# A change to a kernel

A Trainium2 kernel in raw Bass. Each change is traced through the code before it is run; then its result is given, and at the end why.

## The inputs

From the reference program:

~~~python
kernel_name = 'mk_seq_preln_d2_jaxref_r8_2e0dbc'
~~~

The reference program's inputs, by name, type and shape:

~~~text
L0_attn_x: float32 [4, 1024, 128]
L0_attn_Wq: float32 [128, 128]
L0_attn_bq: float32 [128]
L0_attn_Wk: float32 [128, 128]
L0_attn_bk: float32 [128]
L0_attn_Wv: float32 [128, 128]
L0_attn_bv: float32 [128]
L0_attn_Wo: float32 [128, 128]
L0_attn_bo: float32 [128]
L0_ffn_Wr: float32 [128, 8]
L0_ffn_br: float32 [8]
L0_ffn_W1: float32 [8, 128, 128]
L0_ffn_b1: float32 [8, 128]
L0_ffn_W2: float32 [8, 128, 128]
L0_ffn_b2: float32 [8, 128]
L1_attn_Wq: float32 [128, 128]
L1_attn_Wk: float32 [128, 128]
L1_ffn_weight: float32 [128, 128]
L1_ffn_disha: float32 [64, 128]
~~~

## The kernel

This version passes the check below. Parts that the changes do not touch are left out, as marked.

~~~python
# ... lines 1 to 3 stand in the diff
from concourse import mybir
F32 = mybir.dt.float32
BF16 = mybir.dt.bfloat16
ALU = mybir.AluOpType
ACT = mybir.ActivationFunctionType
AX = mybir.AxisListType
P = 128
B, S, D = 4, 1024, 128
H, HD = 16, 8
E, CAP = 8, B * S // 8
TILES = B * S // P
CH = 4
CW = CH * P
CHUNKS = TILES // CH
EPS = 1e-5
GH = 4
NG = B * H // GH
KB = S // P
QC = S // CW
NPROD = 6
# ... lines 24 to 26 left out
AROWS = NPROD * HD + BIASROWS
SROWS = AROWS + MAXROWS
FILL = -3.0e38
BIG = -1.0e30
def bf16_bits(a):
    return (np.ascontiguousarray(a, np.float32).view(np.uint32) >> 16).astype(np.uint16)
def top(a):
    return (np.ascontiguousarray(a, np.float32).view(np.uint32) & np.uint32(0xFFFF0000)).view(np.float32)
def constants():
    pos = np.arange(S) - S // 2
    slopes = np.power(np.float32(2.0 ** (-8.0 / H)), np.arange(1, H + 1, dtype=np.float32)).astype(np.float32)
# ... lines 38 to 40 left out
    krows = np.ones((BIASROWS + MAXROWS, S), np.float32)
    qrows = np.zeros((2, BIASROWS, GH, QC, 2, CW), np.float32)
    for part, s in enumerate((s0, s1, s2)):
        krows[2 * part] = pos // P * P
        krows[2 * part + 1] = pos % P
# ... lines 46 to 55 stand in the diff
    for j in range(CHUNKS):
        sel[np.arange(P) % H, j, j, np.arange(P)] = 1.0
    big = np.zeros((E, E, P), np.float32)
    big[np.arange(E), np.arange(E)] = BIG
    return {
# ... lines 61 to 67 stand in the diff
        "c_same": bf16_bits(same),
        "c_less": bf16_bits(seq[:, None] < seq[None, :]),
        "c_big": bf16_bits(big.reshape(E, E * P)),
        "c_samet": (at[:, None] == at[None, :]).astype(np.float32),
        "c_rank": np.tile((E - np.arange(E)).astype(np.float32), (P, 1)),
    }
def attention_units():
    out = []
    for slot, c in enumerate(range(QC - 1, -1, -1)):
        last = CH * (c + 1)
        mixed = [kb for pair in zip(range(last // 2), range(last - 1, last // 2 - 1, -1)) for kb in pair]
        for kb in mixed:
            d = kb - CH * c
            q0 = P * max(d, 0)
            out.append((slot, c, kb, q0, CW - q0, d >= 0))
    return out
def max_units():
    out = []
    for slot, c in enumerate(range(QC - 1, -1, -1)):
        for t in range(CH * c, CH * c + CH):
            for kc in range(c + 1):
                w = min(CW, P * (t + 1) - CW * kc)
                for pairs in ([(0, 1)] if 2 * w <= CW else [(0,), (1,)]):
                    out.append((slot, t, kc, w, pairs))
    return out
UNITS = attention_units()
NU = len(UNITS)
FIRST = [min(u for u in range(NU) if UNITS[u][0] == s) for s in range(QC)]
LAST = [max(u for u in range(NU) if UNITS[u][0] == s) for s in range(QC)]
DIAG = [u for u in range(NU) if UNITS[u][5]]
MAXUNITS = max_units()
NM = len(MAXUNITS)
# ... lines 100 to 177 stand in the diff
        def sb(name, shape, dt=F32):
            return ctx.enter_context(nc.sbuf_tensor(name, shape, dt))
        def sem(name):
            return ctx.enter_context(nc.semaphore(name))
        bank2 = [ctx.enter_context(nc.psum_tensor(f"bank2_{i}", [P, 2 * CW], F32)) for i in range(2)]
        ring = ctx.enter_context(nc.psum_tensor("ring", [P, RING * CW], F32))
        sums = ctx.enter_context(nc.psum_tensor("sums", [P, CW], F32))
        half = [bank2[0][:, 0:CW], bank2[0][:, CW:2 * CW], bank2[1][:, 0:CW], bank2[1][:, CW:2 * CW]]
        b0, b1_, b2_ = (ring[:, CW * i:CW * i + CW] for i in range(RING))
        b3 = sums[:, :]
        q_dram = nc.dram_tensor("q_rows", (NG, 2, 2, NPROD, HD, S), BF16).ap()
        k_dram = nc.dram_tensor("k_rows", (NG, 2, 2, NPROD, HD, S), BF16).ap()
# ... lines 190 to 196 stand in the diff
        bvb = sb("bvb", [P, D])
        v_all = sb("v_all", [P, NG, KB, GH, HD + 1])
        x_res = sb("x_res", [P, TILES, D])
        w = dict(
            wo=sb("wo", [P, D]), bob=sb("bob", [P, D]), wr=sb("wr", [P, E]), brb=sb("brb", [P, E]), rank=sb("rank", [P, E]),
# ... lines 202 to 205 left out
        ot = sb("sums_in", [P, B, S])
# ... lines 207 to 210 left out
        def load_later_weights(queue):
            loads = [(w["wo"][H * d:H * d + H, :], Wo.rearrange("(h d) n -> d h n", d=HD)[d]) for d in range(HD)]
# ... lines 213 to 225 left out
        NLATER = HD + 15 + D // disha.shape[0] + 1
        def load_sums(sp, b):
            groups = slice(b * H // GH, (b + 1) * H // GH)
            sp.dma_start(ot[:, b, :], o_dram[groups, :, 0:HD].rearrange("g i r s -> r (g i) s")).then_inc(o_in[b], 16)
            sp.dma_start(den[:, b, :],
                         o_dram[groups, :, HD].rearrange("g i (j q) -> (g i) j q", q=P)).then_inc(o_in[b], 16)
# ... lines 232 to 235 left out
        scale = 1.0 / float(np.sqrt(np.float32(HD)))
# ... lines 237 to 240 left out
        NBUF = H // GH
        q_op = asb("q_operand", [P, NBUF, QC, 2, CW], BF16)
        k_op = asb("k_operand", [P, NBUF, 2, S], BF16)
# ... lines 244 to 246 left out
        NLOAD = 2 * (QC + 1)
# ... lines 248 to 250 left out
        def load_operands(sp, n):
            buf = n % NBUF
            for h in range(2):
                rows = slice(64 * h, 64 * h + HD * NPROD)
                for c in range(QC):
                    sp.dma_start(q_op[rows, buf, c, :, :],
                                 q_dram[n, h, :, :, :, CW * c:CW * c + CW].rearrange("j p d s -> (p d) j s")).then_inc(op_in[buf], 16)
                sp.dma_start(k_op[rows, buf, :, :],
                             k_dram[n, h].rearrange("j p d s -> (p d) j s")).then_inc(op_in[buf], 16)
        pre = ExitStack()
        with pre:
# ... lines 262 to 270 left out
            xt = tsb("xt0", [P, 2, CW])
            full = tsb("qk_full", [P, 2, 2, CW])
            rest = tsb("qk_rest", [P, 2, 2, CW])
            parts = tsb("qk_parts", [P, DEEP, 2, 3, S], BF16)
# ... lines 275 to 287 left out
            psV = [half[2], half[3]]
            block = pre.enter_context(nc.Block())
            @block.sync
            def _(sp):
                for b in range(B):
# ... lines 293 to 299 stand in the diff
                                 consts["c_qrows"].bitcast(BF16)[h]).then_inc(const_in, 16)
                    sp.dma_start(k_op[64 * h + HD * NPROD:64 * h + SROWS, :, :, :].rearrange("r n p s -> r (n p) s"),
                                 consts["c_krows"].bitcast(BF16).unsqueeze(1)
                                 .to_broadcast([BIASROWS + MAXROWS, 2 * NBUF, S])).then_inc(const_in, 16)
                for s in range(B):
                    sp.dma_start(x_res[32 * s:32 * s + 32, :, :],
                                 x[s].rearrange("(u t) d -> t u d", t=32)).then_inc(xres_in, 16)
                for k in range(CHUNKS):
                    b, c = k // QC, k % QC
                    groups = slice(4 * b, 4 * b + 4)
                    to = slice(CW * c, CW * c + CW)
                    sp.wait_ge(parts_ready, 2 * (k + 1))
                    sp.wait_ge(mid_ready, 2 * (k + 1))
                    sp.wait_ge(hi_ready, 2 * (k + 1))
                    for z, (rows, part) in enumerate(((q_dram, Q_PART), (k_dram, K_PART))):
                        for p in range(NPROD):
                            sp.dma_start(rows[groups, :, :, p, :, to].rearrange("g h j d s -> (g h j) d s"),
                                         parts[:, b % DEEP, z, part[p], to]).then_inc(parts_out[b], 16)
                    if k == QC - 1:
                        sp.wait_ge(parts_out[0], 16 * NSTORE)
                        load_operands(sp, 0)
                        load_operands(sp, 1)
            @block.gpsimd
            def _(pool):
                nc.gpsimd.memset(half_pow[:, :], -0.5).then_inc(half_ready, 1)
                nc.gpsimd.memset(v_all[:, :, :, :, HD:HD + 1], 1.0).then_inc(ones_ready, 1)
# ... lines 326 to 331 left out
                for k in range(CHUNKS):
                    if k % 2 == 0 and k // 2 + 2 < B:
                        power(k // 2 + 2)
                    for z in range(2):
                        pool.wait_ge(mid_ready, 2 * k + z + 1)
                        to = slice(CW * (k % 2), CW * (k % 2) + CW)
# ... lines 338 to 340 left out
            def _(dve):
# ... lines 342 to 355 left out
                def scales(b):
# ... lines 357 to 360 left out
                    link(nc.vector.scalar_tensor_tensor(r, nt[:, 1, :], 1.5, r, ALU.add, ALU.mult))
                    nc.vector.scalar_tensor_tensor(nm[:, b, :], mv[:, b, :, 0], -1.0, r,
                                                   ALU.mult, ALU.mult).then_inc(moments_ready, 1)
                def norm_rows(k):
                    b = k // 2
                    dve.wait_ge(moments_ready, b + 1)
                    for u in range(CH * k, CH * k + CH):
                        last = nc.vector.tensor_scalar(xn[:, u, :], xn[:, u, :], rs[:, b, u % KB:u % KB + 1],
                                                       nm[:, b, u % KB:u % KB + 1], ALU.mult, ALU.add)
                    last.then_inc(xn_ready, 1)
                def cut(k):
                    for z in range(2):
# ... lines 373 to 377 left out
                        to = slice(CW * (k % 2), CW * (k % 2) + CW)
# ... lines 379 to 383 left out
                    for i in range(CH):
                        t = CH * k + i
                        dst = v_all[:, 4 * (t // KB):4 * (t // KB) + 4, t % KB, :, 0:HD]
                        last = nc.vector.tensor_tensor(
                            dst, psV[k % 2][:, P * i:P * i + P].rearrange("p (g i d) -> p g i d", g=4, i=GH),
                            bvb[:, :].rearrange("p (g i d) -> p g i d", g=4, i=GH), ALU.add)
# ... lines 390 to 404 left out
            def _(pe):
                pe.wait_ge(w_in, 16 * NW)
                def turn(k):
# ... lines 408 to 427 left out
                turn(0)
                for k in range(CHUNKS):
                    if k + 1 < CHUNKS:
                        turn(k + 1)
                    project(k)
            @block.scalar
            def _(act):
# ... lines 435 to 460 left out
                for k in range(CHUNKS):
# ... lines 462 to 466 left out
                    for z, ps in enumerate((psQ, psK)):
# ... lines 468 to 472 left out
                        to = slice(CW * (k % 2), CW * (k % 2) + CW)
                        sc = scale if z == 0 else 1.0
                        nc.scalar.activation(full[:, k % 2, z, :], ps[k % 2], ACT.Identity, bias=bsc[:, z:z + 1], scale=sc)
                        nc.scalar.activation(parts[:, k // 2 % DEEP, z, 0, to], ps[k % 2], ACT.Identity,
                                             bias=bsc[:, z:z + 1], scale=sc).then_inc(hi_ready, 1)
        with att:
            neg_max = asb("neg_max", [P, 2, QC, 2, 2, 2, CH])
            low_max = asb("low_max", [P, 2, 2, 2 * CH])
            mparts = asb("max_parts", [P, QC, 2, MAXROWS, 2 * CH], BF16)
            NROW = 2 * MAXROWS * 2 * CH
            mrows = asb("max_rows_sb", [NROW, QC, P], BF16)
            osum = asb("osum", [P, QC, CW])
            probs = asb("probs", [P, 3, 2, 2, CW])
            m_in = [sem(f"m_in{j}") for j in range(QC)]
            o_out = [sem(f"o_out{j}") for j in range(QC)]
            a_fill, a_read, ring_fill, ring_read = (sem(n) for n in ("a_fill", "a_read", "ring_fill", "ring_read"))
            cut_chain, cut_ready, low_ready = sem("cut_chain"), sem("cut_ready"), sem("low_ready")
            o_clear, masked, pv_done, o_ready = (sem(n) for n in ("o_clear", "masked", "pv_done", "o_ready"))
            NMIN = 2 * MAXROWS
            psA = [t[:, :].rearrange("p (h f) -> p h f", h=2) for t in bank2]
# ... lines 493 to 505 stand in the diff
                            dst = q_op[64 * h + AROWS + m:64 * h + AROWS + m + 1, n % NBUF, c, :, :]
                            sp.dma_start(dst.rearrange("o p (t q) -> o (p t) q", q=P),
                                         mrows[r:r + 2 * CH, slot, :]).then_inc(m_in[slot], 16)
# ... lines 509 to 536 stand in the diff
            @block.tensor
            def _(pe):
                pe.wait_ge(v_ready, CHUNKS)
                pe.wait_ge(hi_ready, 2 * CHUNKS)
                pe.wait_ge(const_in, 16 * NCONST)
                def max_scores(n, k):
                    slot, t, kc, w, pairs = MAXUNITS[k]
                    buf = n % NBUF
                    if k == 0:
                        pe.wait_ge(op_in[buf], 16 * NLOAD * (n // NBUF + 1))
                    if n * NM + k >= 2:
# ... lines 548 to 565 stand in the diff
                    if free:
                        pe.wait_ge(ring_read, free)
                    pe.wait_ge(cut_ready, n * QC + slot + 1)
# ... lines 569 to 576 stand in the diff
                    if u in FIRST:
                        pe.wait_ge(m_in[slot], 16 * NMIN * (n + 1))
                    if free:
                        pe.wait_ge(ring_read, free)
                    for bank, (h, pairs) in enumerate(heads, bank0):
                        rows = slice(64 * h, 64 * h + SROWS)
                        for j, p in enumerate(pairs):
                            guard = diag and 2.0 ** (-8.0 / H * (GH * (n % NBUF) + 2 * h + p + 1)) * (P - 1) > 40
                            last = nc.tensor.matmul(psS[:, bank, w * j:w * j + w],
# ... lines 586 to 596 stand in the diff
                    pe.wait_ge(ring_read, EXPS_END[n, u])
                    if diag:
                        pe.wait_ge(masked, n * len(DIAG) + DIAG.index(u) + 1)
                    if n == 0 and u == 0:
                        pe.wait_ge(o_clear, 1)
                    if u in FIRST and n * QC + slot > 0:
                        pe.wait_ge(o_ready, n * QC + slot)
                    for i in range(GH):
                        last = nc.tensor.matmul(psO[32 * i:32 * i + HD + 1, q0:q0 + w], v_all[:, n, kb, i, :],
# ... lines 606 to 623 stand in the diff
                nc.vector.memset(psO, 0.0).then_inc(o_clear, 1)
                for n in range(NG):
                    if n >= 2:
                        dve.wait_ge(cut_ready, QC * (n - 1))
                    for k, (slot, t, kc, w, pairs) in enumerate(MAXUNITS):
                        dve.wait_ge(a_fill, n * NM + k + 1)
                        src = psA[(n * NM + k) % 2][:, :, 0:w * len(pairs)].rearrange("p h (j f) -> p h j f", f=w)
                        nc.vector.tensor_reduce(neg_max[:, n % 2, slot, kc, :, pairs[0]:pairs[-1] + 1, t % CH], src,
                                                AX.X, ALU.max, negate=True).then_inc(a_read, 1)
                        if k == NM_SLOT[0]:
                            dve.wait_ge(a_read, n * NM + NM_SLOT[0])
                            both = neg_max[:, n % 2, 0, :, :, :, :].rearrange("p k h j t -> p k h (j t)")
                            nc.vector.tensor_tensor(low_max[:, n % 2, :, :], both[:, 0], both[:, 1], ALU.min).then_inc(low_ready, 1)
                for b in range(B - 1):
                    dve.wait_ge(o_in[b], 32)
# ... lines 639 to 646 stand in the diff
                        act.wait_ge(pv_done, n * NU + u - 2)
                    act.wait_ge(ring_fill, turn)
                    h0, pairs = heads[0]
                    src = psS[:, bank:bank + len(heads), 0:w * len(pairs)].rearrange("p k (j f) -> p k j f", f=w)
                    dst = probs[:, u % 3, h0:h0 + len(heads), pairs[0]:pairs[-1] + 1, 0:w]
                    nc.scalar.activation(dst, src, ACT.Exp).then_inc(ring_read, 1)
                def maxima_rows(n, slot, use):
                    bank, _, turn = use
                    act.wait_ge(ring_fill, turn)
                    if n >= 1:
                        act.wait_ge(m_in[slot], 16 * NMIN * n)
                    nc.scalar.copy(mrows[:, slot, :], psS[0:NROW, bank, :].bitcast(BF16)[:, 0:P]).then_inc(ring_read, 1)
                def sums_out(n, slot):
                    act.wait_ge(pv_done, n * NU + LAST[slot] + 1)
                    if n >= 1:
# ... lines 662 to 677 stand in the diff
                def mask(n, u):
                    pool.wait_ge(ring_read, EXPS_END[n, u])
                    tri = probs[:, u % 3, :, :, 0:P].rearrange("p h j q -> p (h j) q")
                    nc.gpsimd.affine_select(out=tri, in_=tri, compare_op=ALU.is_ge, fill=0.0, base=0,
                                            pattern=[[0, GH], [1, P]], channel_multiplier=-1).then_inc(masked, 1)
                def cut_maxima(n, slot):
# ... lines 684 to 690 stand in the diff
                        pool.wait_ge(low_ready, n + 1)
                        first = low_max[:, n % 2, :, :]
                    nc.gpsimd.tensor_copy(hi, first).then_inc(cut_chain, 1)
                    links[0] += 1
                    pool.wait_ge(cut_chain, links[0])
                    nc.gpsimd.tensor_tensor(mid, first, hi, ALU.subtract).then_inc(cut_ready, 1)
                pool.wait_ge(xres_in, 16 * B)
                pool.wait_ge(bob_in, 16)
                for j in range(CHUNKS):
# ... lines 700 to 711 stand in the diff
            identb=identb), out)
def later_stages(nc, ctx, sb, sem, w, shared, out):
    x_res, ot, den, ident, half_pow, half, banks = (
        shared[k] for k in ("x_res", "ot", "den", "ident", "half_pow", "half", "banks"))
    wts_in, o_in, xb_ready, rden_ready, n_later, identb = (
        shared[k] for k in ("wts_in", "o_in", "xb_ready", "rden_ready", "n_later", "identb"))
# ... lines 718 to 723 left out
    at = sb("at", [P, 2, CH, P])
    xn2 = sb("xn2", [P, TILES, D])
    xt2 = sb("xt2", [P, 2, CW])
# ... lines 727 to 743 left out
    hott = sb("hott", [E, 2, CW])
    noth = sb("noth", [E, 2, CW], BF16)
    xg = sb("xg", [P, 2, CH, D])
    xgt = sb("xgt", [P, 2, CW])
    hid = sb("hid", [P, 3, CW])
    xe = sb("xe", [P, 2, CH, D + 4])
    xt3 = sb("xt3", [P, CW])
    ut = sb("ut", [P, CW])
# ... lines 752 to 755 left out
    xt4 = sb("xt4", [P, CW])
# ... lines 757 to 771 left out
    psRb, psProj, psT2, psLg = [half[0], half[1]], [banks[0], banks[1]], [half[2], banks[2]], half[3]
    psFold = banks[3]
    psZ = [banks[0], banks[1]]
    psY = banks[2]
    psG = banks[3]
    psT3, psU, psS = half[0], half[1], half[0]
# ... lines 778 to 782 left out
    SLOTS = {"t3": 4, "u": 5, "s": 6, "mask": 10, "mix": 11, "t4": 14, "f": 15}
    def slots():
        for n in range((CHUNKS + 1) * E + max(SLOTS.values())):
            due = [(name, (n - E - at) // E) for name, at in SLOTS.items()
                   if n >= E + at and (n - E - at) % E == 0 and (n - E - at) // E < CHUNKS]
# ... lines 788 to 790 left out
    def _(sp):
        for j in range(CHUNKS):
            sp.wait_ge(res_ready, j + 1)
            for s in range(B):
                dst = out[s].rearrange("(u t) d -> t u d", t=32)[:, CH * j:CH * j + CH, :]
                sp.dma_start(dst, res[32 * s:32 * s + 32, j % 2, :, :]).then_inc(res_out[j % 2], 16)
        for i in range(2):
            sp.wait_ge(res_out[i], 16 * B * CHUNKS // 2)
    @block.gpsimd
    def _(pool):
        for h, (a, z) in enumerate(SPANS):
            pool.wait_ge(ve2_ready, h + 1)
            c = slice(CH * a, CH * z)
# ... lines 804 to 808 left out
    def _(dve):
# ... lines 810 to 815 left out
        def norm(src, dst):
# ... lines 817 to 827 left out
            link(nc.vector.scalar_tensor_tensor(nt[:, 0, :], nt[:, 1, :], 1.5, rs[:, :], ALU.add, ALU.mult))
# ... lines 829 to 833 left out
        def divide(j):
# ... lines 835 to 837 left out
            nc.vector.tensor_tensor(at[:, j % 2, :, :].rearrange("p i (s t) -> p s i t", s=B),
                                    ot[:, :, P * j:P * j + P].rearrange("p s (i t) -> p s i t", t=32),
                                    psRb[j % 2].rearrange("p (s i t) -> p s i t", s=B, i=CH), ALU.mult).then_inc(at_ready, 1)
        def add(j):
            dve.wait_ge(proj_psum, j + 1)
            if j == 0:
                dve.wait_ge(xb_ready, CHUNKS)
            rows = x_res[:, CH * j:CH * j + CH, :]
            nc.vector.tensor_tensor(rows, rows, psProj[j % 2].rearrange("p (i d) -> p i d", i=CH), ALU.add).then_inc(x1_ready, 1)
            dve.wait_ge(x1_ready, j + 1)
            for i in range(CH):
                last = nc.vector.bn_stats(stats2[:, CH * j + i, :], x_res[:, CH * j + i, :])
            last.then_inc(stats_ready, 1)
# ... lines 851 to 857 left out
        def scales(h):
            c = slice(CH * SPANS[h][0], CH * SPANS[h][1])
# ... lines 860 to 862 left out
            link(nc.vector.scalar_tensor_tensor(rs2[:, c], nt2[:, 1, c], 1.5, rs2[:, c], ALU.add, ALU.mult))
            nc.vector.scalar_tensor_tensor(nt2[:, 2, c], mv2[:, c, 0], -1.0, rs2[:, c],
                                           ALU.mult, ALU.mult).then_inc(scales_ready, 1)
        def apply(j):
            dve.wait_ge(scales_ready, span_of[j] + 1)
            for u in range(CH * j, CH * j + CH):
                last = nc.vector.tensor_scalar(xn2[:, u, :], x_res[:, u, :], rs2[:, u:u + 1], nt2[:, 2, u:u + 1],
                                               ALU.mult, ALU.add)
            last.then_inc(xn2_by_dve, 1)
        divide(0)
        for j in range(CHUNKS):
            if j + 1 < CHUNKS:
                divide(j + 1)
            add(j)
# ... lines 877 to 892 left out
        bc = lambda a: a.unsqueeze(2).to_broadcast([P, TILES, E])
        link(nc.vector.tensor_tensor(lg[:, :, :], psLg.rearrange("p (u e) -> p u e", e=E)[:, 0:TILES, :],
                                     brb[:, :].unsqueeze(1).to_broadcast([P, TILES, E]), ALU.add))
# ... lines 896 to 899 left out
        link(nc.vector.tensor_tensor(hot[:, :, :], hot[:, :, :], rank[:, :].unsqueeze(1).to_broadcast([P, TILES, E]), ALU.mult))
# ... lines 901 to 904 left out
        link(nc.vector.tensor_reduce(col[:, 2, :], ex[:, :, :], AX.X, ALU.add))
# ... lines 906 to 925 left out
        nc.vector.tensor_tensor(wft[:, :], psFold[:, P:2 * P], dis[:, :], ALU.add).then_inc(fold_ready, 1)
# ... lines 927 to 946 left out
        for expert, due in slots():
            for name, j in due:
# ... lines 949 to 968 left out
                if name == "f":
# ... lines 970 to 972 left out
                    nc.vector.tensor_tensor(res[:, j % 2, :, :], x_res[:, CH * j:CH * j + CH, :],
                                            psOut.rearrange("p (i d) -> p i d", i=CH), ALU.add).then_inc(res_ready, 1)
# ... lines 975 to 980 left out
    def _(pe):
# ... lines 982 to 994 left out
        def turned(j):
            if j in BY_DVE:
                pe.wait_ge(xn2_by_dve, BY_DVE.index(j) + 1)
            else:
                pe.wait_ge(xn2_by_act, BY_ACT.index(j) + 1)
# ... lines 1000 to 1118 left out
    def _(act):
# ... lines 1120 to 1164 left out
        for n, (expert, due) in enumerate(slots()):
            for name, j in due:
# ... lines 1167 to 1174 left out
                if name == "s":
                    act.wait_ge(s_psum, j + 1)
                    nc.scalar.activation(th[:, :, :].rearrange("p i t -> p (i t)"), psS, ACT.Tanh,
                                         scale=1.0 / float(np.sqrt(np.float32(D)))).then_inc(th_ready, 1)
# ... lines 1179 to 1198 left out
def kernel(**inputs):
# ... lines 1200 to 1202 left out
    arrays, args, consts = {}, [], {}
    for name in _INS:
        a = np.ascontiguousarray(inputs[name])
        arrays[f"in_{name}"] = a
        args.append(nc.dram_tensor(f"in_{name}", a.shape, mybir.dt.from_np(a.dtype), kind="ExternalInput").ap())
    for name, a in constants().items():
        arrays[name] = a
        consts[name] = nc.dram_tensor(name, a.shape, mybir.dt.from_np(a.dtype), kind="ExternalInput").ap()
# ... lines 1211 to 1213 left out
~~~

## The check

Each version is built for the chip and then run in the instruction-level simulator with its race detector on. The run must end, and the outputs must be finite and agree with the reference within bounds. A version can fail by a data race, a semaphore race, a deadlock, NaN or inf, wrong values, a read of memory that it has not written, or a refusal by the build. The simulator fills memory that was never written with NaN and refuses most reads of bytes that still belong to an earlier tile.

## Change 1, to the kernel above

~~~diff
--- before.py
+++ after.py
@@ -1,3 +1,4 @@
+from collections import deque
 from contextlib import ExitStack
 import numpy as np
 import concourse.bass as bass
@@ -46,10 +47,8 @@
         by_half = s.reshape(H // GH, 2, 2).transpose(1, 0, 2)[:, :, None, :, None]
         qrows[:, 2 * part] = by_half
         qrows[:, 2 * part + 1] = by_half
-    r, k = np.arange(P)[:, None] % 64, np.arange(P)[None, :]
-    idm = np.stack([r + 64 * a == k for a in range(2)], 1)
-    after = np.stack([np.where(k > r + 64 * a, FILL, 0.0) for a in range(2)], 1)
-    ahead = np.stack([np.where(r + 64 * a > k, FILL, 0.0) for a in range(2)], 1)
+    r, k = np.arange(P)[:, None], np.arange(P)[None, :]
+    after, ahead = np.where(k > r, FILL, 0.0), np.where(r > k, FILL, 0.0)
     seq, at = np.arange(P) // 32, np.arange(P) % 32
     same = seq[:, None] == seq[None, :]
     sel = np.zeros((H, CHUNKS, CHUNKS, P), np.float32)
@@ -61,7 +60,7 @@
         "c_qrows": bf16_bits(qrows.reshape(2, BIASROWS, GH * QC * 2 * CW)),
         "c_krows": bf16_bits(krows),
         "c_identb": bf16_bits(np.eye(P)),
-        "c_masks": bf16_bits(np.stack([idm, after, ahead], 1).reshape(P, 6 * P)),
+        "c_masks": bf16_bits(np.stack([after, ahead], 1).reshape(P, 2 * P)),
         "c_ident": np.eye(P, dtype=np.float32),
         "c_sel": sel.reshape(P, CHUNKS * P),
         "c_incl": bf16_bits(same & (at[:, None] <= at[None, :])),
@@ -100,78 +99,116 @@
 NM_SLOT = [sum(1 for m in MAXUNITS if m[0] <= slot) for slot in range(QC)]
 PAIR, NEAR, FAR, BOTH = ((0, (0,)), (1, (0,))), ((0, (1,)),), ((1, (1,)),), ((0, (0, 1)), (1, (0, 1)))
 RING = 3
+NPROBS = 3
 def exp_items(u):
-    return [("S", u, BOTH)] if 2 * UNITS[u][4] <= CW else [("S", u, PAIR), ("S", u, NEAR), ("S", u, FAR)]
-def exp_time(item):
-    _, u, heads = item
-    return 176 + 0.83 * sum(len(pairs) for _, pairs in heads) * UNITS[u][4]
+    return [(u, BOTH)] if 2 * UNITS[u][4] <= CW else [(u, PAIR), (u, NEAR), (u, FAR)]
+def exp_time(heads, w):
+    return 176 + 0.83 * sum(len(pairs) for _, pairs in heads) * w
 def max_time(k):
     slot, t, kc, w, pairs = MAXUNITS[k]
-    return 156 + 1.04 * 2 * len(pairs) * w
-def step_order(with_b, with_a):
-    b, a = [], []
-    if with_b:
-        for u in range(NU + 2):
-            b += [(item, exp_time(item)) for item in (exp_items(u) if u < NU else ())]
-            if u < NU and u in DIAG:
-                b.append((("M", u), 0))
-            if u > 1:
-                b.append((("V", u - 2), 0))
-                if u - 2 in LAST:
-                    b.append((("O", LAST.index(u - 2)), 600))
-            if u == 1:
-                b.append((("L", QC - 1), 260))
-    if with_a:
-        for k in range(NM):
-            a.append((("A", k), max_time(k)))
-            if k + 1 == NM_SLOT[0]:
-                a.append((("F", 0), 0))
-            if k == NM_SLOT[0] + 2:
-                a.append((("T", 0), 0))
-        a.append((("F", 1), 0))
-    out, done_a, done_b = [], 0.0, 0.0
-    tot_a = sum(w for _, w in a) or 1
-    tot_b = sum(w for _, w in b) or 1
-    while a or b:
-        if b and (not a or done_b / tot_b <= done_a / tot_a):
-            item, w = b.pop(0)
-            done_b += w
+    return 160 + 1.04 * 2 * len(pairs) * w
+def stream(w):
+    return max(55, w / 2.4 + 5)
+def plan():
+    SEM, DRAIN, COPY, CUT, HOP, MASK = 60, 170, 260, 500, 2600, 660
+    s_todo = deque((n, *item) for n in range(NG) for u in range(NU) for item in exp_items(u))
+    a_todo = deque((n, k) for n in range(NG) for k in range(NM))
+    v_todo = deque((n, u) for n in range(NG) for u in range(NU))
+    t_todo = deque((n, slot) for n in range(NG) for slot in range(QC))
+    parts_left = {(n, u): len(exp_items(u)) for n in range(NG) for u in range(NU)}
+    pe = act = dve = pool = 0.0
+    ring_free, a_free = [0.0] * RING, [0.0] * 2
+    head, turn, held = 0, 0, [0] * RING
+    exps_done, probs_done, pv_end, o_end, cut_end, rows_end = {}, {}, {}, {}, {}, {}
+    order, exps_end, turn_use = [], {}, {}
+    while s_todo or a_todo or v_todo or t_todo:
+        ways = []
+        if s_todo:
+            n, u, heads = s_todo[0]
+            g, slot = n * NU + u, UNITS[u][0]
+            if (n, slot) in rows_end and (g < NPROBS or g - NPROBS in pv_end):
+                if len(heads) == 2 and head == RING - 1:
+                    if heads is PAIR:
+                        first = (n, u, NEAR)
+                        s_todo.remove(first)
+                        s_todo.appendleft(first)
+                    else:
+                        s_todo.popleft()
+                        s_todo.extendleft([(n, u, heads[1:]), (n, u, heads[:1])])
+                        parts_left[n, u] += 1
+                    n, u, heads = s_todo[0]
+                banks = range(head, head + len(heads))
+                ready = max([ring_free[i] for i in banks] + [rows_end[n, slot] if u in FIRST else 0])
+                ways.append((ready, act, "S"))
+        if a_todo:
+            n, k = a_todo[0]
+            if not s_todo or n <= s_todo[0][0] + 1:
+                ways.append((a_free[(n * NM + k) % 2], dve + 600, "A"))
+        if v_todo:
+            n, u = v_todo[0]
+            if (n, u) in probs_done:
+                ready = probs_done[n, u]
+                if u in FIRST:
+                    ready = max(ready, o_end.get(n * QC + UNITS[u][0] - 1, 0))
+                ways.append((ready, act + 600, "V"))
+        if t_todo:
+            if t_todo[0] in cut_end:
+                ways.append((max(cut_end[t_todo[0]], ring_free[head]), 0, "T"))
+        start, _, kind = min((max(pe, w[0]) if max(pe, w[0]) > pe + 150 else pe, w[1], w[2]) for w in ways)
+        start = max(start, max(w[0] for w in ways if w[2] == kind))
+        if kind == "S":
+            n, u, heads = s_todo.popleft()
+            g, w = n * NU + u, UNITS[u][4]
+            banks = range(head, head + len(heads))
+            head = (head + len(heads)) % RING
+            turn += 1
+            order.append(("S", n, u, heads, (banks[0], max(held[i] for i in banks), turn)))
+            pe = start + max(len(pairs) for _, pairs in heads) * stream(w) + (60 if UNITS[u][5] else 0)
+            act = max(act, pe + DRAIN + SEM, pv_end[g - NPROBS] + SEM if g >= NPROBS else 0) + exp_time(heads, w)
+            for i in banks:
+                held[i], ring_free[i] = turn, act + SEM
+            parts_left[n, u] -= 1
+            if parts_left[n, u] == 0:
+                exps_end[n, u] = turn
+                probs_done[n, u] = act + SEM
+                if UNITS[u][5]:
+                    order.append(("M", n, u))
+                    pool = max(pool, act + SEM) + MASK
+                    probs_done[n, u] = pool + SEM
+        elif kind == "A":
+            n, k = a_todo.popleft()
+            order.append(("A", n, k))
+            slot, t, kc, w, pairs = MAXUNITS[k]
+            pe = start + len(pairs) * stream(w) + (140 if kc == t // CH else 0)
+            dve = max(dve, pe + DRAIN + SEM) + max_time(k)
+            a_free[(n * NM + k) % 2] = dve + SEM
+            if k + 1 in NM_SLOT:
+                slot = NM_SLOT.index(k + 1)
+                order.append(("F", n, slot))
+                pool = max(pool, dve + SEM) + CUT
+                cut_end[n, slot] = pool + SEM
+        elif kind == "V":
+            n, u = v_todo.popleft()
+            order.append(("V", n, u))
+            pe = start + 4 * UNITS[u][4] / 2.4 + 40
+            pv_end[n * NU + u] = pe + DRAIN
+            if u in LAST:
+                slot = LAST.index(u)
+                order.append(("O", n, slot))
+                act = max(act, pe + DRAIN + SEM) + 600
+                o_end[n * QC + slot] = act + SEM
         else:
-            item, w = a.pop(0)
-            done_a += w
-        out.append(item)
-    return out
-def ring_plan():
-    orders, use, exps_end = {}, {}, {}
-    head, turn, held = 0, 0, [0] * RING
-    for n in range(-1, NG):
-        todo = step_order(n >= 0, n + 1 < NG)
-        done = []
-        while todo:
-            item = todo.pop(0)
-            if item[0] == "S" and len(item[2]) == 2 and head == RING - 1:
-                u = item[1]
-                if item[2] is PAIR:
-                    at = todo.index(("S", u, NEAR))
-                    todo[at] = item
-                    item = ("S", u, NEAR)
-                else:
-                    todo.insert(0, ("S", u, item[2][1:]))
-                    item = ("S", u, item[2][:1])
-            if item[0] in "SLT":
-                size = len(item[2]) if item[0] == "S" else 1
-                banks = range(head, head + size)
-                head = (head + size) % RING
-                turn += 1
-                use[n, item] = (banks[0], max(held[i] for i in banks), turn)
-                for i in banks:
-                    held[i] = turn
-                if item[0] == "S":
-                    exps_end[n, item[1]] = turn
-            done.append(item)
-        orders[n] = done
-    return orders, use, exps_end
-ORDERS, USE, EXPS_END = ring_plan()
+            n, slot = t_todo.popleft()
+            turn += 1
+            order.append(("T", n, slot, (head, held[head], turn)))
+            turn_use[n, slot] = turn
+            pe = start + 60
+            act = max(act, pe + DRAIN + SEM) + COPY
+            held[head], ring_free[head] = turn, act + SEM
+            head = (head + 1) % RING
+            rows_end[n, slot] = act + HOP
+    return order, exps_end, turn_use
+ORDER, EXPS_END, TURN = plan()
 def build(nc, x, Wq, bq, Wk, bk, Wv, bv, Wo, bo, Wr, br, W1, b1, W2, b2, W1q, W1k, Wf, disha, consts, out):
     ctx = ExitStack()
     with ctx:
@@ -190,7 +227,7 @@
         o_dram = nc.dram_tensor("weighted_sums", (NG, GH, HD + 1, S), F32).ap()
         ident = sb("ident", [P, P])
         identb = sb("identb", [P, P], BF16)
-        masks = sb("masks", [P, 3, 2, P], BF16)
+        masks = sb("masks", [P, 2, P], BF16)
         half_pow = sb("half_pow", [P, TILES // 2])
         wq, wk, wv = sb("wq", [P, D]), sb("wk", [P, D]), sb("wv", [P, D])
         bqc, bkc = sb("bqc", [P, 1]), sb("bkc", [P, 1])
@@ -293,7 +330,7 @@
                     sp.dma_start(xn[:, b * KB:(b + 1) * KB, :],
                                  x[b].rearrange("(u p) d -> p u d", p=P)).then_inc(x_in[b], 16)
                 sp.dma_start(identb[:, :], consts["c_identb"].bitcast(BF16)).then_inc(const_in, 16)
-                sp.dma_start(masks[:, :, :, :].rearrange("p k a q -> p (k a q)"),
+                sp.dma_start(masks[:, :, :].rearrange("p k q -> p (k q)"),
                              consts["c_masks"].bitcast(BF16)).then_inc(const_in, 16)
                 for h in range(2):
                     sp.dma_start(q_op[64 * h + HD * NPROD:64 * h + AROWS, :, :, :, :].rearrange("r n c p f -> r (n c p f)"),
@@ -493,13 +530,11 @@
             psS = ring[:, :].rearrange("p (k f) -> p k f", k=RING)
             psO = b3
             block = att.enter_context(nc.Block())
-            def turn_step(n, slot):
-                return USE[(n - 1, ("T", slot)) if slot == 0 else (n, ("L", slot))]
             @block.sync
             def _(sp):
                 def rows_of_maxima(n, slot):
                     c = QC - 1 - slot
-                    sp.wait_ge(ring_read, turn_step(n, slot)[2])
+                    sp.wait_ge(ring_read, TURN[n, slot])
                     for h in range(2):
                         for m in range(MAXROWS):
                             r = (h * MAXROWS + m) * 2 * CH
@@ -509,28 +544,27 @@
                 for b in range(B):
                     sp.wait_ge(parts_out[b], 16 * NSTORE)
                 sp.dma_start(w["bob"][:, :], bo.partition_broadcast(P)).then_inc(bob_in, 16)
-                for n in range(-1, NG):
-                    if n >= 0 and n + 2 < NG:
-                        if n >= 2:
-                            sp.wait_ge(ring_fill, EXPS_END[n - 2, NU - 1])
-                        load_operands(sp, n + 2)
-                    if n >= 1 and n % 4 == 0:
-                        b = n // 4 - 1
-                        for slot in range(QC):
-                            sp.wait_ge(o_out[slot], 16 * GH * n)
-                        load_sums(sp, b)
-                    for item in ORDERS[n]:
-                        if item[0] == "O":
-                            slot = item[1]
-                            c = QC - 1 - slot
-                            sp.wait_ge(o_ready, n * QC + slot + 1)
-                            for i in range(GH):
-                                sp.dma_start(o_dram[n, i, :, CW * c:CW * c + CW],
-                                             osum[32 * i:32 * i + HD + 1, slot, :]).then_inc(o_out[slot], 16)
-                        elif item[0] == "T":
-                            rows_of_maxima(n + 1, item[1])
-                        elif item[0] == "L":
-                            rows_of_maxima(n, item[1])
+                begun = set()
+                for kind, n, *args in ORDER:
+                    if kind == "S" and n not in begun:
+                        begun.add(n)
+                        if n + 2 < NG:
+                            if n >= 2:
+                                sp.wait_ge(ring_fill, EXPS_END[n - 2, NU - 1])
+                            load_operands(sp, n + 2)
+                        if n >= 1 and n % 4 == 0:
+                            for slot in range(QC):
+                                sp.wait_ge(o_out[slot], 16 * GH * n)
+                            load_sums(sp, n // 4 - 1)
+                    if kind == "O":
+                        slot = args[0]
+                        c = QC - 1 - slot
+                        sp.wait_ge(o_ready, n * QC + slot + 1)
+                        for i in range(GH):
+                            sp.dma_start(o_dram[n, i, :, CW * c:CW * c + CW],
+                                         osum[32 * i:32 * i + HD + 1, slot, :]).then_inc(o_out[slot], 16)
+                    elif kind == "T":
+                        rows_of_maxima(n, args[0])
                 for slot in range(QC):
                     sp.wait_ge(o_out[slot], 16 * GH * NG)
                 load_sums(sp, B - 1)
@@ -548,18 +582,18 @@
                         pe.wait_ge(a_read, n * NM + k - 1)
                     ps = psA[(n * NM + k) % 2]
                     diag = kc == t // CH
+                    if diag:
+                        for h in range(2):
+                            ends = ps[:, h, 0:w * len(pairs)].rearrange("p (j f) -> p j f", f=w)[:, :, w - P:w]
+                            nc.tensor.matmul(ends, identb[:, :], masks[:, 0:1, :].to_broadcast([P, len(pairs), P]),
+                                             start=True, stop=False, skip_group_check=True)
                     for j, p in enumerate(pairs):
                         for h in range(2):
                             rows = slice(64 * h, 64 * h + AROWS)
                             last = nc.tensor.matmul(ps[:, h, w * j:w * j + w],
                                                     q_op[rows, buf, t // CH, p, P * (t % CH):P * (t % CH) + P],
-                                                    k_op[rows, buf, p, CW * kc:CW * kc + w], start=True, stop=not diag)
-                        if diag:
-                            for a in range(2):
-                                for h in range(2):
-                                    rows = slice(64 * h, 64 * h + 64)
-                                    last = nc.tensor.matmul(ps[:, h, w * j + w - P + 64 * a:w * j + w], masks[rows, 0, a, :],
-                                                            masks[rows, 1, a, 64 * a:P], start=False, stop=a == 1)
+                                                    k_op[rows, buf, p, CW * kc:CW * kc + w], start=not diag, stop=True,
+                                                    skip_group_check=diag)
                     last.then_inc(a_fill, 1)
                 def turn_maxima(n, slot, use):
                     bank, free, _ = use
@@ -569,8 +603,7 @@
                     nc.tensor.transpose(psS[0:NROW, bank, :].bitcast(BF16)[:, 0:P],
                                         mparts[:, slot, :, :, :].rearrange("p h m t -> p (h m t)"),
                                         identb[:, :]).then_inc(ring_fill, 1)
-                def scores(n, item, use):
-                    _, u, heads = item
+                def scores(n, u, heads, use):
                     slot, c, kb, q0, w, diag = UNITS[u]
                     buf = n % NBUF
                     bank0, free, _ = use
@@ -586,11 +619,8 @@
                                                     k_op[rows, buf, p, P * kb:P * kb + P],
                                                     q_op[rows, buf, c, p, q0:q0 + w], start=True, stop=not guard)
                             if guard:
-                                both = slice(64 * h, 64 * h + 64)
-                                nc.tensor.matmul(psS[:, bank, w * j:w * j + 64], masks[both, 0, 0, :],
-                                                 masks[both, 2, 0, 0:64], start=False, stop=False)
-                                last = nc.tensor.matmul(psS[:, bank, w * j:w * j + P], masks[both, 0, 1, :],
-                                                        masks[both, 2, 1, :], start=False, stop=True)
+                                last = nc.tensor.matmul(psS[:, bank, w * j:w * j + P], identb[:, :], masks[:, 1, :],
+                                                        start=False, stop=True)
                     last.then_inc(ring_fill, 1)
                 def weighted_sums(n, u):
                     slot, c, kb, q0, w, diag = UNITS[u]
@@ -606,18 +636,15 @@
                                                 probs[:, u % 3, i // 2, i % 2, 0:w], start=u in FIRST, stop=u in LAST,
                                                 tile_position=(0, 32 * i))
                     last.then_inc(pv_done, 1)
-                for n in range(-1, NG):
-                    for item in ORDERS[n]:
-                        if item[0] == "A":
-                            max_scores(n + 1, item[1])
-                        elif item[0] == "T":
-                            turn_maxima(n + 1, item[1], USE[n, item])
-                        elif item[0] == "L":
-                            turn_maxima(n, item[1], USE[n, item])
-                        elif item[0] == "S":
-                            scores(n, item, USE[n, item])
-                        elif item[0] == "V":
-                            weighted_sums(n, item[1])
+                for kind, n, *args in ORDER:
+                    if kind == "A":
+                        max_scores(n, *args)
+                    elif kind == "T":
+                        turn_maxima(n, *args)
+                    elif kind == "S":
+                        scores(n, *args)
+                    elif kind == "V":
+                        weighted_sums(n, *args)
             @block.vector
             def _(dve):
                 dve.wait_ge(hi_ready, 2 * CHUNKS)
@@ -639,8 +666,7 @@
                     nc.vector.reciprocal(den[:, b, :], den[:, b, :]).then_inc(rden_ready, 1)
             @block.scalar
             def _(act):
-                def exps(n, item, use):
-                    _, u, heads = item
+                def exps(n, u, heads, use):
                     w = UNITS[u][4]
                     bank, _, turn = use
                     if n * NU + u >= 3:
@@ -662,16 +688,13 @@
                         act.wait_ge(o_out[slot], 16 * GH * n)
                     nc.scalar.copy(osum[:, slot, :], psO).then_inc(o_ready, 1)
                 load_later_weights(act)
-                for n in range(-1, NG):
-                    for item in ORDERS[n]:
-                        if item[0] == "S":
-                            exps(n, item, USE[n, item])
-                        elif item[0] == "T":
-                            maxima_rows(n + 1, item[1], USE[n, item])
-                        elif item[0] == "L":
-                            maxima_rows(n, item[1], USE[n, item])
-                        elif item[0] == "O":
-                            sums_out(n, item[1])
+                for kind, n, *args in ORDER:
+                    if kind == "S":
+                        exps(n, *args)
+                    elif kind == "T":
+                        maxima_rows(n, *args)
+                    elif kind == "O":
+                        sums_out(n, *args)
             @block.gpsimd
             def _(pool):
                 links = [0]
@@ -684,7 +707,7 @@
                     if slot == 1:
                         pool.wait_ge(a_read, n * NM + NM_SLOT[slot])
                     if n >= 1:
-                        pool.wait_ge(ring_fill, turn_step(n - 1, slot)[2])
+                        pool.wait_ge(ring_fill, TURN[n - 1, slot])
                     first = neg_max[:, n % 2, slot, 0, :, :, :].rearrange("p h j t -> p h (j t)")
                     hi, mid = mparts[:, slot, :, 0, :], mparts[:, slot, :, 1, :]
                     if slot == 0:
@@ -700,12 +723,11 @@
                     rows = x_res[:, CH * j:CH * j + CH, :]
                     nc.gpsimd.tensor_tensor(rows, rows, w["bob"][:, :].unsqueeze(1).to_broadcast([P, CH, D]),
                                             ALU.add).then_inc(xb_ready, 1)
-                for n in range(-1, NG):
-                    for item in ORDERS[n]:
-                        if item[0] == "M":
-                            mask(n, item[1])
-                        elif item[0] == "F":
-                            cut_maxima(n + 1, item[1])
+                for kind, n, *args in ORDER:
+                    if kind == "M":
+                        mask(n, *args)
+                    elif kind == "F":
+                        cut_maxima(n, *args)
         later_stages(nc, ctx, sb, sem, w, dict(
             x_res=x_res, ot=ot, den=den, ident=ident, half_pow=half_pow, half=half, banks=[b0, b1_, b2_, b3],
             wts_in=wts_in, o_in=o_in, xb_ready=xb_ready, rden_ready=rden_ready, n_later=NLATER,
~~~

### Trace

1. Hunks in order.
- A `deque` import.
- Host constants: `c_masks` goes from six P-wide planes to two, `after` and `ahead`.
- Planning: `plan()` makes one global `ORDER` from estimated times. It replaces the per-group `ORDERS`, and it also produces `EXPS_END` and `TURN`.
- SBUF: `masks` becomes `[P, 2, P]`, and its DMA changes to suit.
- Sync queue: it walks `ORDER`. Operand loads and `load_sums` move to the first "S" of each group.
- `max_scores`: an identity mask product opens the bank, and the score products add to it.
- `scores`: one identity product replaces two half products.
- Tensor, scalar and gpsimd queues walk `ORDER`. The cut waits on `TURN[n - 1, slot]`.

2. Mask shapes. `c_masks` is `[128, 256]`, and `masks` flattened is also 256 columns. `const_in` still receives one increment of 16 for it, so `NCONST` is undisturbed. `identb.T @ masks[:, 0]` gives FILL where key > query. `masks[:, 1]` gives FILL where key partition > query column. Both have the wanted orientation. All operands are bf16 in SBUF and the output is fp32 in PSUM.

3. Does the early mask survive in `max_scores`? For t=4, kc=1, w is 128 and both pairs share bank h. One `start=True` product writes both ends. The Trainium skill's PSUM page says the first product clears the bits of the bank over the written quadrants. A later product without that flag adds where the bit is set and overwrites elsewhere. The pair products use `start=not diag`, which is False, so pair 1 does not clear pair 0. With w=384 and one pair, columns 0 to 255 overwrite and 256 to 383 add. The values are right.

4. In `scores`, the data product has `start=True`, and then the identity product adds over P columns before the next pair starts. Pair 1's clear comes after pair 0 is complete. `exp` of about -3e38 is 0. Closed.

5. Ring banks. Each item gets the next turn, and `held` gives the last turn on each bank. PE increments `ring_fill` and ACT increments `ring_read` in that same order. When a BOTH item is split, `parts_left` rises by one, so `EXPS_END` records the last part. When PAIR meets head 2, NEAR is moved in front: NEAR takes bank 2 and PAIR takes 0 and 1. A single T in between moves PAIR to 1 and 2. Only two T items in between would make `remove` look for a missing NEAR, and T items lie many units apart.

6. Operand loads. NG=16, NBUF=4. "A" of group n' needs `n' <= s_todo[0][0] + 1`, so all of S(n'-2) has been popped and load n' stands earlier on the sync queue. The overwrite waits for `EXPS_END[n - 2, NU - 1]`, which lies earlier in the order. Max rows are rewritten only after `ring_read >= TURN`. Closed.

7. Can T(n,0) come before A(n,14)? DVE makes `low_max` only after reducing k = NM_SLOT[0]. Slot 0 counts 8+1+1+2+2 = 14 units, so NM is 20. The old order held T until k=16, while the new one relies on times. After A(n,13), with w=512, `dve` is at least pe + 230 + 1225. T is ready at `dve + 620`, so it ties only once pe has advanced about 1925 ns. A(n,14) is free at the end of unit 12. An S raises `act` by up to about 1026 and soon gives A the smaller key. The inversion looks remote, though no line forbids it.

8. Pool order. F(n,slot) waits for T(n-1,slot). Twenty A units separate F(n-1,1) from F(n,1), and a ready T has key 0 in ties, so T comes first. Closed by the times.

9. Now the sync queue's `load_sums`. At the first "S" of group n, for n=4, it executes `sp.wait_ge(o_out[slot], 16 * GH * n)` for slot 0 and slot 1. That is 16*4*4 = 256. Each "O" contributes four DMAs of 16, or 64, so 256 needs O(0..3, slot). O(3,1) is issued by this same sync queue when it reaches that entry of `ORDER`. Is O(3,1) always before the first S(4)?

10. In `plan`, O(3,1) is appended only when V(3,11) is popped. S(4,0) has g=48 and requires only `(4,0) in rows_end` and `45 in pv_end`, meaning V(3,9). Nothing requires V(3,10) or V(3,11). The old code finished the whole list of group 3, its "O" entries included, before the waits of group 4. That boundary is gone.

11. Which comes first by the model? V(3,11) waits for `probs_done`. Unit 11 is diagonal, so that is exp end + 60 + 660 + 60, or 780 ns after the last exp. S(4,0) waits for `rows_end[4,0]`.
- DVE per group: slot 0 is 8*1225 + 692 + 1225 + 2*959 + 2*1225, about 16085. Slot 1 is about 6285. The total is about 22370.
- ACT per group: 4608*4*0.83, about 15300, plus eight wide units at 3*176, four narrow at 176, two O at 600 and two T at 260. The total is about 21950.

12. If group 3 starts when its rows arrive, group 4's rows arrive about 22370 later. Group 3's exps end about 450 + 21950 after that start, and V(3,11) becomes ready 780 later, near 23180. S(4,0) therefore wins by about 800 ns. If rows are earlier, it wins by more. PE is busy about 20500 of each 22400, so both sides slip, but ACT's own stalls on V(g-3) and masks also delay V(3,11). The same choice recurs at n=8 and n=12, and one such inversion is enough.

13. Consequence at n=4. The sync queue waits for `o_out[1] >= 256` with only 192 possible, because the last four stores lie behind the wait on the same queue. Nobody else issues them. PE goes on until it needs later rows or operands from this queue, and then stops.

14. Remaining queues. ACT's `o_out` waits of 64*n name earlier groups already stored in order. The DVE reuse wait `QC * (n - 1)` covers the cut of n-2. `probs` uses u % 3 with NU=12, so it keeps its rotation. No fault there.

15. Weighing. Values, masks and ring reuse hold. The `low_max` order of step 7 is only a remote risk. The sync wait of step 9 blocks for ever if the planner starts group 4, 8 or 12 before the last weighted sum of the previous group. The modelled times favour exactly that. The forecast is a hang. The residual doubt lies in the scheduling arithmetic, since a late row delivery at all three boundaries would avoid it.

Verdict before the run: it deadlocks (chance of passing: 27 in 100).

### Result

The version deadlocked.

~~~text
DeadlockException: Deadlock detected!
simulate(): machine quiescent with 20 timeline(s) still parked — deadlock:
  core 0 I-2497: parked on SemWait { wait: SyncWait { sync_type: semaphore, id: 143, ant_name: Some("m_in1"), wait_mode: sem_ge_imm, wait_value: Some(320), wait_reg: None }, receive_overhead_ns: 12 }
  core 0 I-5588: parked on SemWait { wait: SyncWait { sync_type: semaphore, id: 146, ant_name: Some("a_fill"), wait_mode: sem_ge_imm, wait_value: Some(114), wait_reg: None }, receive_overhead_ns: 7 }
  core 0 I-6534: parked on SemWait { wait: SyncWait { sync_type: semaphore, id: 148, ant_name: Some("ring_fill"), wait_mode: sem_ge_imm, wait_value: Some(152), wait_reg: None }, receive_overhead_ns: 8 }
[cut]
~~~

## Trying a fix

Steps 9 to 13 found it. `m_in1` at 320 is 64*5: the tensor queue wants group 4's slot 1 rows, whose DMAs sit on the sync queue behind `o_out[1] >= 256`. `a_fill` 114, A(5,13), and `ring_fill` 152 are waits behind that stalled tensor queue.

~~~diff
--- before.py
+++ after.py
@@ -553,8 +553,4 @@
                                 sp.wait_ge(ring_fill, EXPS_END[n - 2, NU - 1])
                             load_operands(sp, n + 2)
-                        if n >= 1 and n % 4 == 0:
-                            for slot in range(QC):
-                                sp.wait_ge(o_out[slot], 16 * GH * n)
-                            load_sums(sp, n // 4 - 1)
                     if kind == "O":
                         slot = args[0]
@@ -564,4 +560,8 @@
                             sp.dma_start(o_dram[n, i, :, CW * c:CW * c + CW],
                                          osum[32 * i:32 * i + HD + 1, slot, :]).then_inc(o_out[slot], 16)
+                        if slot == QC - 1 and n % 4 == 3 and n + 1 < NG:
+                            for done in range(QC):
+                                sp.wait_ge(o_out[done], 16 * GH * (n + 1))
+                            load_sums(sp, n // 4)
                     elif kind == "T":
                         rows_of_maxima(n, args[0])
~~~

The sums are now loaded right after O(3,1), O(7,1) and O(11,1) are stored, so both `o_out` counts of 64*(n+1) come from DMAs already issued, and later stores follow the wait on the same queue. The last load after the loop stays the only one for group 15. The sync queue pauses for those stores, which delays rows but blocks nothing for ever. Left over is the order of step 7, T(n,0) before A(n,14), unguarded in later groups; it looks remote. Chance of passing: 84 in 100.

The patched version passed the check.

The patched version passes, and it was not run on a chip. The waits now follow, on the same queue, all the stores that complete the two awaited counts, so this is a cure. "64*5" rests on the left-out MAXROWS being 2. Step 7's order, T(n,0) against A(n,14), is still unguarded in `plan()` and could be mended there.

## Why change 1 failed

A queue that waits for its own DMAs must have issued them first, and a later entry of the same queue cannot help it. Here the rule is broken by `sp.wait_ge(o_out[slot], 16 * GH * n)` at the first "S" of a group, together with the admission test `g - NPROBS in pv_end`, which lets the next group start without the last "O". The old code walked `ORDERS[3]` fully first, which protected the same wait. A chip would hang too: by the code no other queue issues these stores, and the Trainium skill's page on debugging hangs lists unsatisfiable semaphore waits as a cause.

The trace in hindsight. The forecast was right. Steps 9 and 10 decided it: 256 against 192 on `o_out[1]`, with only V(3,9) required before S(4,0). The recount confirms NM = 20, the sums of about 22370 and 21950 ns and the 1925 ns of step 7. Steps 11 and 12 rested on a modelled guess for which entry `plan()` puts first. The message supports that inversion at group 4, although it does not print the sync queue's own wait. The order doubt of step 7 and the double "T" of step 5 stand equally in the patched version, so its pass settles them for this plan in the simulator.

To carry over. When per-group orders are merged into one planned order, check each wait that one queue makes for its own DMAs: every awaited issue must stand before the wait on that queue. The planner's admission conditions can ensure this, or the wait can be tied to the entry that issues the last awaited DMA, as the patch does; the planner's time estimates alone do not ensure it.
